# A change to a kernel

A Trainium2 kernel in Tile. Each change is traced through the code before it is run; then its result is given, and at the end why.

## The inputs

From the reference program:

~~~python
kernel_name = 'mk_gnn_ffn_d4_gnn_r16_c24d12'
~~~

The reference program's inputs, by name, type and shape:

~~~text
x: float32 [3125, 256]
src: int32 [53125]
dst: int32 [53125]
edge_attr_64: float32 [53125, 64]
edge_weight: float32 [53125]
L0_gnn_W: float32 [256, 256]
L0_gnn_b: float32 [256]
L0_gnn_a_src: float32 [1, 8, 32]
L0_gnn_a_trg: float32 [1, 8, 32]
L0_ffn_Wr: float32 [256, 8]
L0_ffn_br: float32 [8]
L0_ffn_W1: float32 [8, 256, 512]
L0_ffn_b1: float32 [8, 512]
L0_ffn_W2: float32 [8, 512, 256]
L0_ffn_b2: float32 [8, 256]
L0_ffn_gamma: float32 [256]
L0_ffn_beta: float32 [256]
L1_gnn_weight: float32 [256, 256]
L1_ffn_router_w1: float32 [256, 128]
L1_ffn_router_b1: float32 [128]
L1_ffn_router_w2: float32 [128, 6]
L1_ffn_router_b2: float32 [6]
L1_ffn_expert_w1: float32 [6, 256, 256]
L1_ffn_expert_b1: float32 [6, 256]
L1_ffn_expert_w2: float32 [6, 256, 256]
L1_ffn_expert_b2: float32 [6, 256]
L1_ffn_expert_w3: float32 [6, 256, 256]
L1_ffn_expert_b3: float32 [6, 256]
L2_gnn_W1: float32 [256, 256]
L2_gnn_b1: float32 [256]
L2_gnn_W2: float32 [256, 256]
L2_gnn_b2: float32 [256]
L2_gnn_W3: float32 [256, 256]
L2_gnn_b3: float32 [256]
L2_ffn_router_w: float32 [32, 256]
L2_ffn_router_b: float32 [32]
L2_ffn_W1: float32 [32, 256, 64]
L2_ffn_b1: float32 [32, 64]
L2_ffn_W2: float32 [32, 64, 256]
L2_ffn_b2: float32 [32, 256]
L3_gnn_W1: float32 [320, 256]
L3_gnn_b1: float32 [256]
L3_gnn_W2: float32 [256, 256]
L3_gnn_b2: float32 [256]
L3_gnn_Wg: float32 [320, 256]
L3_gnn_bg: float32 [256]
L3_gnn_gamma: float32 [256]
L3_gnn_beta: float32 [256]
L3_ffn_gamma: float32 [256]
L3_ffn_beta: float32 [256]
L3_ffn_Wr: float32 [256, 8]
L3_ffn_br: float32 [8]
L3_ffn_W1: float32 [8, 256, 512]
L3_ffn_b1: float32 [8, 512]
L3_ffn_W2: float32 [8, 512, 256]
L3_ffn_b2: float32 [8, 256]
~~~

## The kernel

This version passes the check below. Parts that the changes do not touch are left out, as marked.

~~~python
import itertools
from contextlib import ExitStack, contextmanager
import concourse.bass as bass
import concourse.tile as tile
from concourse import bass_isa, mybir
from concourse._compat import with_exitstack
from concourse.masks import make_identity
F32 = mybir.dt.float32
I32 = mybir.dt.int32
BF16 = mybir.dt.bfloat16
F32R = mybir.dt.float32r
AF = mybir.ActivationFunctionType
ALU = mybir.AluOpType
AX = mybir.AxisListType
P = 128
N = 3125
NB = 25
LAST = N - (NB - 1) * P
NPAD = P * NB
D = 256
KD = D // P
# ... lines 22 to 28 left out
NW = T3 // CW
# ... lines 30 to 34 left out
EPS = 1e-5
GROUPS = [(g, min(4, NB - g)) for g in range(0, NB, 4)]
SLACK = 511
PANEL = P * NB * P
def nodes(b):
    return LAST if b == NB - 1 else P
# ... lines 41 to 43 left out
def gnn_ffn_kernel(ctx: ExitStack, tc: tile.TileContext, a: dict, out: bass.AP):
    nc = tc.nc
    V, S, PE, G = nc.vector, nc.scalar, nc.tensor, nc.gpsimd
    dram = ctx.enter_context(tc.tile_pool(name="dram", bufs=1, space=bass.MemoryType.DRAM))
    keep = ctx.enter_context(tc.tile_pool(name="keep", bufs=1))
# ... lines 49 to 57 left out
    def banks(n, sums=0):
        with ExitStack() as es:
            pools = [es.enter_context(tc.tile_pool(name=f"psum{len(psum)}{i}", bufs=k, space=bass.MemoryType.PSUM))
                     for i, k in enumerate((n, sums)) if k]
            psum.append(pools)
            yield Reuse(pools)
            psum.pop()
    def bank(name):
        return psum[-1][0].tile([P, 512], F32, tag="bank", name=name)
    def sum_bank(name):
        return psum[-1][1].tile([P, 512], F32, tag="sums", name=name)
# ... lines 69 to 77 left out
        nc.sync.dma_start(t, bass.AP(tensor=vec.tensor, offset=vec.offset, ap=[[0, P], [1, n]]))
# ... lines 79 to 86 left out
    xl = keep.tile([P, NB, D], F32, name="xl")
    xT = keep.tile([P, KD, NPAD], F32, name="xT")
# ... lines 89 to 94 left out
    before = keep.tile([P, P], F32, name="before")
    V.memset(before, 1.0)
    G.affine_select(out=before, in_=before, pattern=[[-1, P]], compare_op=ALU.is_gt, fill=0.0, base=0,
                    channel_multiplier=1)
# ... lines 99 to 101 left out
    G.iota(pcol, pattern=[[0, 1]], base=0, channel_multiplier=1, allow_small_or_imprecise_dtypes=True)
    iota_m = keep.tile([P, 32], F32, name="iota_m")
    G.iota(iota_m, pattern=[[1, 32]], base=-64, channel_multiplier=0, allow_small_or_imprecise_dtypes=True)
    src_i = keep.tile([P, T], I32, name="src_i")
    nc.sync.dma_start(src_i, a["src_c"])
    dcol = keep.tile([P, T], F32, name="dcol")
    sidx = keep.tile([P, T], I32, name="sidx")
    dinv = keep.tile([P, NB], F32, name="dinv")
    rows_d = dram.tile([2, EPAD], F32, name="rows_d")
    adj = dram.tile([NB * PANEL + P, 2], F32, name="adj")
    acc0 = [dram.tile([NPAD + P, MW], F32, name=f"acc0_{k}") for k in range(NACC)]
    acc3 = [dram.tile([NPAD + P, D], F32, name=f"acc3_{k}") for k in range(NACC)]
# ... lines 114 to 118 left out
    def same_target(pool, rows, j, t):
        m = pool.tile([P, P], F32, name="same")
        V.tensor_scalar(m, rows[:, j * P : (j + 1) * P], dcol[:, t : t + 1], None, op0=ALU.is_equal)
        return m
    def stats(pool, src, g, n, eps=EPS):
        mv = pool.tile([P, 4, 2], F32, name="mv")
        for i in range(n):
            st = pool.tile([P, 6], F32, name="bnst")
            V.bn_stats(st, src[:, g + i, :])
            V.bn_aggr(mv[:, i, :], st)
        V.tensor_scalar_add(mv[:, :n, 1], mv[:, :n, 1], eps)
        S.activation(mv[:, :n, 1], mv[:, :n, 1], AF.Sqrt)
        V.reciprocal(mv[:, :n, 1], mv[:, :n, 1])
        return mv
    def normed(dst, src, mv, i):
        V.tensor_scalar(dst, src, mv[:, i, 0:1], mv[:, i, 1:2], op0=ALU.subtract, op1=ALU.mult)
    def turn(src, dstT, g, n):
        for k in range(KD):
            p = bank("turn")
# ... lines 138 to 150 stand in the diff
    def softmax(pool, v, nb, e, name):
        m = pool.tile([P, nb], F32, name=f"{name}_m")
        V.tensor_reduce(m, v, axis=AX.X, op=ALU.max)
        o = pool.tile([P, nb, e], F32, name=f"{name}_o")
        V.tensor_tensor(o, v, m[:, :, None].to_broadcast([P, nb, e]), op=ALU.subtract)
        S.activation(o, o, AF.Exp)
        s = pool.tile([P, nb], F32, name=f"{name}_s")
        V.tensor_reduce(s, o, axis=AX.X, op=ALU.add)
# ... lines 159 to 161 left out
    def first_max(pool, v, nb, e, name):
        m = pool.tile([P, nb], F32, name=f"{name}_m")
        V.tensor_reduce(m, v, axis=AX.X, op=ALU.max)
        oh = pool.tile([P, nb, e], F32, name=f"{name}_oh")
        at = iota_m[:, None, :e].to_broadcast([P, nb, e])
        V.tensor_tensor(oh, v, m[:, :, None].to_broadcast([P, nb, e]), op=ALU.is_equal)
        V.tensor_tensor(oh, oh, at, op=ALU.mult)
        i = pool.tile([P, nb], F32, name=f"{name}_i")
        V.tensor_reduce(i, oh, axis=AX.X, op=ALU.min)
        V.tensor_tensor(oh, at, i[:, :, None].to_broadcast([P, nb, e]), op=ALU.is_equal)
        return m, oh
    def top2(pool, v, nb, e, name):
# ... lines 174 to 180 left out
        V.tensor_tensor(w2, m2, m1, op=ALU.subtract)
        S.activation(w2, w2, AF.Exp)
# ... lines 183 to 185 left out
        V.tensor_tensor(w2, w2, w1, op=ALU.mult)
# ... lines 187 to 224 left out
    def gather(dst, table, idx):
        return G.indirect_dma_start(out=dst, out_offset=None, in_=table,
                             in_offset=bass.IndirectOffsetOnAxis(ap=idx, axis=0)).ins
    def scatter_add(table, idx, src):
        return G.indirect_dma_start(out=table, out_offset=bass.IndirectOffsetOnAxis(ap=idx, axis=0), in_=src,
                             in_offset=None, compute_op=ALU.add).ins
# ... lines 231 to 239 left out
        for v, by, to in ((src, float(P - NB * P * P), e), (dst, float(PANEL - P), q)):
# ... lines 241 to 244 left out
        V.tensor_tensor(q, q, dst, op=ALU.add)
        V.tensor_tensor(e, e, q, op=ALU.add)
    def edges_and_gat():
        with ExitStack() as es:
# ... lines 249 to 255 left out
            with tc.tile_pool(name="zeros", bufs=1) as zp:
# ... lines 257 to 283 left out
                with tc.tile_pool(name="proj", bufs=3) as pp:
                    hst = pool.tile([P, 2, NB, HEADS], F32, name="hst")
                    t0_v = t0.rearrange("(b p) d -> p b d", p=P)
                    for b in range(NB):
# ... lines 288 to 292 left out
                        for w, vec in ((0, as_all), (1, at_all)):
                            pr = pp.tile([P, D], F32, name="pr")
                            V.tensor_tensor(pr, hp, vec, op=ALU.mult)
                            V.tensor_reduce(hst[:, w, b, :], pr.rearrange("p (h f) -> p h f", h=HEADS),
                                            axis=AX.X, op=ALU.add)
                for w, t in ((0, hs_d), (1, ht_d)):
                    nc.sync.dma_start(t.rearrange("(b p) h -> p b h", p=P), hst[:, w])
            with tc.tile_pool(name="prep", bufs=2) as pp, tc.tile_pool(name="prep1", bufs=1) as p1:
# ... lines 301 to 339 left out
            with tc.tile_pool(name="attn", bufs=1) as ap:
# ... lines 341 to 359 left out
            with tc.tile_pool(name="msg", bufs=4) as mp, tc.tile_pool(name="msgr", bufs=2) as rp:
# ... lines 361 to 377 left out
        with tc.tile_pool(name="l0end", bufs=3) as pool:
# ... lines 379 to 393 left out
    def ffn0(step=None):
# ... lines 395 to 397 left out
        with tc.tile_pool(name="f0", bufs=1) as pool, tc.tile_pool(name="f0w", bufs=2) as wp:
# ... lines 399 to 437 left out
            for i, (oh, wt) in enumerate(chosen):
# ... lines 439 to 442 left out
                at = pool.tile([P, 1], I32, name=f"at{i}")
# ... lines 444 to 450 left out
            for g, n in GROUPS:
                c = n * P
                hT = wp.tile([P, 2, FB, 512], F32, name="hT")
                for i in range(2):
                    for f in range(FB):
                        hidden(hT[:, i, f, :c], AF.Gelu, [w1[:, i, k, f * P : (f + 1) * P] for k in range(KD)],
                               [xT[:, k, g * P : g * P + c] for k in range(KD)], c, b1c[:, i, f : f + 1])
# ... lines 458 to 460 left out
                for j in range(n):
# ... lines 462 to 466 left out
                    V.tensor_tensor(z[:, j, :], z[:, j, :], xl[:, g + j, :], op=ALU.add)
                    if step:
                        step()
                mv = stats(wp, z, 0, n)
                for j in range(n):
                    normed(z[:, j, :], z[:, j, :], mv, j)
                    V.tensor_tensor(z[:, j, :], z[:, j, :], gamma, op=ALU.mult)
                    V.tensor_tensor(z[:, j, :], z[:, j, :], beta, op=ALU.add)
                    r = nodes(g + j)
                    V.tensor_tensor(x[:r, g + j, :], x[:r, g + j, :], z[:r, j, :], op=ALU.add)
    def gnn1(table=adj, plane=1, step=None):
        norm_x()
        with tc.tile_pool(name="g1", bufs=1) as pool, tc.tile_pool(name="g1p", bufs=3) as pp:
            w = load_k(pool, a["L1_gnn_weight"], D, "w")
            xw = pool.tile([P, NB, D], F32, name="xw")
            for b in range(NB):
                p = bank("xw")
                times(p[:, :D], xT, b, w, slice(0, D))
                move(xw[:, b, :], p[:, :D])
# ... lines 486 to 494 stand in the diff
    def zero_slots(zero):
        w = zero.shape[1] // D * D
        flat = xs.rearrange("(p b) d -> p (b d)", p=P)
# ... lines 498 to 501 left out
    class Stream:
        def __init__(self, steps, blocks=STREAM):
            self.steps, self.left, self.active = steps, list(blocks), []
        def complete(self, b):
            if self.left and b == sum(self.left[0]) - 1:
                self.active.append(self.steps(*self.left.pop(0)))
        def step(self, most=9):
            self.active = [it for i, it in enumerate(self.active) if i >= most or next(it, self) is not self]
        def rest(self, most=9):
            for b in range(NB):
                self.complete(b)
            while self.active:
                self.step(most)
    class Routed:
        def __init__(self, pool, E, k, size, packed, own):
            self.E, self.k, self.size, self.packed, self.own = E, k, size, packed, own
            self.groups = (N * k + E * (size - 1)) // size
            n_routed[0] += 1
            self.name = f"slots{n_routed[0]}"
# ... lines 521 to 524 left out
            self.run_ = pool.tile([P, E], F32, name="run")
            self.base = pool.tile([P, E], F32, name="base")
            V.tensor_scalar(self.base, iota_w[:, :E], float(CAP if own else 0), None, op0=ALU.mult)
            V.tensor_copy(self.run_, self.base)
            self.marks = [pool.tile([P, NB, E], F32, name=f"marks{i}") for i in range(k)]
            self.slot = [pool.tile([P, NB], F32, name=f"slot{i}") for i in range(k)]
            self.sent = [pool.tile([P, NB], I32, name=f"sent{i}") for i in range(k)]
            self.back = [pool.tile([P, NB], I32, name=f"back{i}") for i in range(k)] if own else self.sent
            self.n, self.end, self.excl = (pool.tile([P, E], F32, name=f"groups{i}") for i in range(3))
# ... lines 534 to 539 stand in the diff
                    out=xs, out_offset=bass.IndirectOffsetOnAxis(ap=at[: nodes(b), b : b + 1], axis=0),
                    in_=xl[: nodes(b), b, :], in_offset=None).ins
                tc.declare_no_dep(ins, group=self.name, reason="no two tokens have one slot")
                tc.add_to_no_dep_group(self.name, ins)
        def place(self, pool, g, n):
# ... lines 545 to 553 left out
            for i, w in enumerate((self.all_ones, self.upto)):
                PE.matmul(part(i), w[: nodes(g)], both[: nodes(g)], start=True, stop=True)
# ... lines 556 to 561 left out
            V.tensor_tensor(place, place, part(1), op=ALU.subtract)
            for m, f, at in zip(self.marks, self.slot, self.sent):
                t = pool.tile([P, 4, E], F32, name="here")
                V.tensor_tensor(t[:, :n], place, m[:, g : g + n, :], op=ALU.mult)
                V.tensor_reduce(f[:, g : g + n], t[:, :n], axis=AX.X, op=ALU.add)
                if self.own:
                    V.tensor_copy(at[:, g : g + n], f[:, g : g + n])
            if self.own:
                for b in range(g, g + n):
                    self.send(b)
        def in_groups(self):
            for m, f, at in zip(self.marks, self.slot, self.back):
# ... lines 574 to 576 left out
                V.tensor_copy(at, f)
        def count(self, pool):
# ... lines 579 to 583 left out
            V.tensor_tensor(count, self.run_, self.base, op=ALU.subtract)
# ... lines 585 to 587 left out
            V.tensor_tensor(more, count[:, :, None].to_broadcast([P, E, J]),
                            iota_w[:, None, :J].to_broadcast([P, E, J]), op=ALU.is_gt)
            V.tensor_reduce(self.n, more, axis=AX.X, op=ALU.add)
            V.tensor_tensor_scan(self.end, self.all_ones[:, :E], self.n, 0.0, op0=ALU.mult, op1=ALU.add)
            V.tensor_tensor(self.excl, self.end, self.n, op=ALU.subtract)
            V.scalar_tensor_tensor(self.base, self.excl, float(size), self.base, op0=ALU.mult, op1=ALU.subtract)
            if not self.own:
                self.in_groups()
            V.tensor_tensor(past, iota_w[:, :NG, None].to_broadcast([P, NG, E]),
                            self.end[:, None, :].to_broadcast([P, NG, E]), op=ALU.is_ge)
            V.tensor_reduce(self.owner, past, axis=AX.X, op=ALU.add)
            V.tensor_scalar(self.owner, self.owner, float(E - 1), None, op0=ALU.min)
            V.tensor_scalar(f, self.owner, float(P), pcol, op0=ALU.mult, op1=ALU.add)
            V.tensor_copy(self.rows, f)
            if self.own:
                V.tensor_tensor(past, past, self.n[:, None, :].to_broadcast([P, NG, E]), op=ALU.mult)
                V.tensor_reduce(self.near, past, axis=AX.X, op=ALU.add)
                V.tensor_tensor(self.near, iota_w[:, :NG], self.near, op=ALU.subtract)
                V.tensor_scalar(self.near, self.near, float(CAP // size - 1), float(size // 2), op0=ALU.min,
                                op1=ALU.mult)
                V.scalar_tensor_tensor(f, self.owner, float(CAP // 2), self.near, op0=ALU.mult, op1=ALU.add)
# ... lines 609 to 614 stand in the diff
                y = pool.tile([P, D], F32, name=f"back{i}", bufs=6)
                gather(y[: nodes(b)], ys[: self.groups * self.size, :], at[: nodes(b), b : b + 1])
                out.append(y)
            return out
        def run(self, pool, ahead, stages, compute):
            n = 2 * P // self.size
            rows = "(p j) d -> p j d" if n == 1 else "(j p) d -> p j d"
# ... lines 622 to 624 left out
            def slots(t, s):
                return t[s * 2 * P : (s + 1) * 2 * P, :].rearrange(rows, p=P)
            def bring(s):
                ws[s] = []
                for q in range(s * n, s * n + n):
                    w = pool.tile([P, self.packed.shape[1]], F32, name="packed", bufs=n * (ahead + stages + 1))
                    gather(w, self.packed, self.rows[:, q : q + 1])
                    ws[s].append(w)
            def come(s):
                xg = pool.tile([P, 2, D], F32, name="xg", bufs=ahead + 1)
                if self.own:
                    gather(xg.rearrange("p j d -> p (j d)"), xs.rearrange("(r j) d -> r (j d)", j=2),
                           self.first[:, s : s + 1])
# ... lines 638 to 647 stand in the diff
                    self.send(b)
            for s in range(steps + ahead + stages):
                if s < steps:
# ... lines 651 to 654 left out
                if 0 <= r < steps:
                    xg = loaded.pop(r)
                    p = bank("turn")
# ... lines 658 to 662 left out
                    move(xg_t.rearrange("p k c -> p (k c)"), p)
                    turned[r] = xg_t
                r = s - ahead
# ... lines 666 to 671 stand in the diff
            normed(xl[:, g + i, :], x[:, g + i, :], mv, i)
    def turn_steps(g, n):
        for k in range(KD):
            p = bank("turn")
            for i in range(n):
# ... lines 677 to 688 stand in the diff
            self.weights = [pool.tile([P, NB], F32, name=f"share{i}") for i in range(2)]
        def take(self, pool, lg, g, n, E):
            for i, (m, w) in enumerate(top2(pool, lg, n, E, f"top{n}")):
                V.tensor_copy(self.routed.marks[i][:, g : g + n, :], m)
                V.tensor_copy(self.weights[i][:, g : g + n], w)
    class Experts1:
        E = 6
        def __init__(self, es):
            self.pool = pool = es.enter_context(tc.tile_pool(name="f1", bufs=1))
# ... lines 698 to 701 left out
            self.routed = Routed(pool, self.E, 2, 2 * P, a["L1_ffn_packed"], True)
            self.top = TopTwo(pool, self.routed)
# ... lines 704 to 706 left out
        def steps(self, g, n):
# ... lines 708 to 713 left out
            for k in range(KD):
                PE.matmul(p[:, :c], self.rw1[:, k, :], xT[:, k, g * P : g * P + c], start=(k == 0), stop=(k == KD - 1))
# ... lines 716 to 722 left out
            yield
            lg = wp.tile([P, n, E], F32, name=f"lg{n}")
            V.tensor_tensor(lg, p[:, : n * E].rearrange("p (b e) -> p b e", e=E),
# ... lines 726 to 732 stand in the diff
                    w = w[0]
                    at = 3 * KD * D
                    for i in range(2):
                        h = wp.tile([P, KD, 2 * P], F32, name=f"h{i}")
                        for m in range(KD):
                            hidden(h[:, m, :], AF.Relu,
                                   [w[:, (i * KD + k) * D + m * P : (i * KD + k) * D + (m + 1) * P]
                                    for k in range(KD)], [src[:, k, :] for k in range(KD)], 2 * P, w[:, at : at + 1])
                            at += 1
                        src = h
                        yield
                    p = bank("y")
                    for j in range(2):
                        for k in range(KD):
                            PE.matmul(p[:, j * D : (j + 1) * D], src[:, k, j * P : (j + 1) * P],
                                      w[:, (2 * KD + k) * D : (2 * KD + k + 1) * D], start=(k == 0),
                                      stop=(k == KD - 1))
# ... lines 750 to 756 stand in the diff
            ws = [load_k(pool, a[f"L2_gnn_W{i}_T"], D, f"w{i}") for i in (1, 2, 3)]
            bs = [load(pool, a[f"L2_gnn_b{i}_c"], [P, KD], f"b{i}") for i in (1, 2)]
            b3 = row_to_all(pool, a["L2_gnn_b3"], D, "b3")
            dinv_r = pool.tile([P, NPAD], F32, name="dinv_r")
            for g, n in GROUPS:
# ... lines 762 to 766 left out
            hT = xT
            for layer in range(3):
                for b in range(NB):
# ... lines 770 to 773 left out
                    else:
                        S.mul(src[:, b, :], p[:, :D], dinv[:, b : b + 1])
                if layer < 2:
                    def done(k, g, n, p):
                        cols = slice(g * P, (g + n) * P)
                        z = zp.tile([P, 512], F32, name="z")
                        V.tensor_tensor(z[:, : n * P], p, dinv_r[:, cols], op=ALU.mult)
                        S.activation(xT[:, k, cols], z[:, : n * P], AF.Relu, bias=bs[layer][:, k : k + 1])
                    with tc.tile_pool(name="g2pT", bufs=3) as pp:
                        by_target_T(pp, src, table, 0, done)
                else:
                    def done(b, p):
                        z = zp.tile([P, D], F32, name="z3")
                        V.scalar_tensor_tensor(z, p, dinv[:, b : b + 1], b3, op0=ALU.mult, op1=ALU.add)
                        V.tensor_tensor(x[: nodes(b), b, :], z[: nodes(b)], x[: nodes(b), b, :], op=ALU.add)
                    with tc.tile_pool(name="g2p", bufs=2) as pp:
                        by_target(pp, src, table, 0, done)
    class Experts2:
# ... lines 792 to 816 left out
        def run(self):
            H = self.H
            with tc.tile_pool(name="f2w", bufs=2) as wp:
                hs = []
                for i in range(3):
                    h = self.pool.tile([P, 2, P], F32, name=f"hs{i}")
                    V.memset(h[H : 2 * H], 1.0)
                    hs.append(h)
                self.routed.count(wp)
                turns = itertools.count()
                def compute(src, ws, yg):
                    h = hs[next(turns) % 3]
                    p = bank("hidden")
                    for j, w in enumerate(ws):
                        for k in range(KD):
                            PE.matmul(p[:H, j * P : (j + 1) * P], w[:, k * H : (k + 1) * H],
                                      src[:, k, j * P : (j + 1) * P], start=(k == 0), stop=(k == KD - 1))
                        S.activation(h[:H, j, :], p[:H, j * P : (j + 1) * P], AF.Relu,
                                     bias=w[:H, KD * H + D : KD * H + D + 1])
                    yield
                    p = bank("y")
                    for j, w in enumerate(ws):
                        PE.matmul(p[:, j * D : (j + 1) * D], h[: H + 1, j, :], w[: H + 1, KD * H : KD * H + D],
                                  start=True, stop=True)
                    V.tensor_scalar_max(yg.rearrange("p j d -> p (j d)"), p, 0.0)
                self.routed.run(wp, 5, 2, compute)
                for b in range(NB):
                    y, = self.routed.fetch(wp, b)
                    r = nodes(b)
                    V.tensor_tensor(x[:r, b, :], x[:r, b, :], y[:r], op=ALU.add)
    def gnn3():
        DE = 64
        norm_x()
        table = dram.tile([NPAD, 2 * D], F32, name="t3")
        with tc.tile_pool(name="g3", bufs=1) as pool, tc.tile_pool(name="g3w", bufs=4) as wp, \
                tc.tile_pool(name="g3r", bufs=2) as rp:
# ... lines 853 to 855 left out
            for i, (wn, bn) in enumerate((("L3_gnn_W1", "L3_gnn_b1"), ("L3_gnn_Wg", "L3_gnn_bg"))):
                cols = slice(i * D, (i + 1) * D)
# ... lines 858 to 865 left out
            rows = table.rearrange("(b p) c -> p b c", p=P)
# ... lines 867 to 872 left out
            for c in range(-(-T3 // CT)):
                drow = index_rows(rp, 0, c, "drow3")
                for j0 in range(0, min(CT, T3 - c * CT), 4):
                    t0 = c * CT + j0
                    at = wp.tile([DE, 4 * P], F32, name="at")
# ... lines 878 to 909 left out
            with tc.tile_pool(name="g3e", bufs=2) as ep:
                for g, n in GROUPS:
                    total = sum_tables(ep, acc3, D, g, n)
                    V.tensor_tensor(total[:, :n], total[:, :n], xl[:, g : g + n, :], op=ALU.add)
                    mv = stats(ep, total, 0, n)
# ... lines 915 to 921 left out
    class Experts3:
        E, F = 8, 512
        def __init__(self, es):
            self.pool = pool = es.enter_context(tc.tile_pool(name="f3", bufs=1))
# ... lines 926 to 929 left out
            self.routed = Routed(pool, self.E, 2, 2 * P, a["L3_ffn_packed"], True)
            self.top = TopTwo(pool, self.routed)
# ... lines 932 to 934 left out
        def steps(self, g, n):
# ... lines 936 to 938 left out
            mv = stats(wp, xl, g, n)
            for i in range(n):
                z = xl[:, g + i, :]
                normed(z, z, mv, i)
            yield
            z = xl[:, g : g + n, :]
# ... lines 945 to 950 left out
            for j in range(n):
                times(p[:, j * E : (j + 1) * E], xT, g + j, self.wr, slice(0, E))
            yield
            lg = wp.tile([P, n, E], F32, name=f"lg{n}")
            V.tensor_tensor(lg, p[:, : n * E].rearrange("p (b e) -> p b e", e=E),
# ... lines 956 to 962 stand in the diff
                def compute(src, w, yg):
                    w = w[0]
                    w2, b1 = KD * F, KD * F + FB * D
                    h = wp.tile([P, FB, 2 * P], F32, name="h")
                    for f in range(FB):
                        hidden(h[:, f, :], AF.Gelu, [w[:, k * F + f * P : k * F + (f + 1) * P] for k in range(KD)],
                               [src[:, k, :] for k in range(KD)], 2 * P, w[:, b1 + f : b1 + f + 1])
                    yield
                    p = bank("y")
                    for j in range(2):
                        for f in range(FB):
                            PE.matmul(p[:, j * D : (j + 1) * D], h[:, f, j * P : (j + 1) * P],
                                      w[:, w2 + f * D : w2 + (f + 1) * D], start=(f == 0), stop=(f == FB - 1))
# ... lines 976 to 982 stand in the diff
        with banks(8):
            norm_x()
        table = dram.tile([NPAD, 2 * D], F32, name="t3w")
        with ExitStack() as es:
# ... lines 987 to 989 left out
            ep = work.enter_context(tc.tile_pool(name="v3e", bufs=1))
# ... lines 991 to 993 left out
            for i, (wn, bn) in enumerate((("L3_gnn_W1", "L3_gnn_b1"), ("L3_gnn_Wg", "L3_gnn_bg"))):
                cols = slice(i * D, (i + 1) * D)
                nc.sync.dma_start(wx[:, :, cols], a[wn][:D, :].rearrange("(k p) c -> p k c", p=P))
                nc.sync.dma_start(we[:, cols], a[wn][D:, :])
                v = a[bn]
                nc.sync.dma_start(b_all[:, cols], bass.AP(tensor=v.tensor, offset=v.offset, ap=[[0, P], [1, D]]))
# ... lines 1000 to 1003 left out
            rows = table.rearrange("(b p) c -> p b c", p=P)
            with banks(8):
                for b in range(NB):
                    p = bank("node")
                    times(p, xT, b, wx, slice(0, 2 * D))
                    nd = wp.tile([P, 2, D], F32, name="gate", bufs=4).rearrange("p j d -> p (j d)")
                    V.tensor_tensor(nd, p, b_all, op=ALU.add)
                    nc.sync.dma_start(rows[:, b, :], nd)
            two = lambda ap: ap.rearrange("p (j c) -> p j c", j=2)
            def enter(g):
                at = wp.tile([DE, GT * P], F32, name="at", bufs=4)
                nc.sync.dma_start(at, a["edge_attr_T"][:, g * GT * P : (g + 1) * GT * P])
# ... lines 1016 to 1067 left out
            def finish(g, n):
# ... lines 1069 to 1072 left out
                mv = stats(ep, total, 0, n)
# ... lines 1074 to 1088 left out
            with banks(2) as beside_banks, banks(4, 2):
                entered, ready = {}, {}
                for g in range(T3 // GT + 2):
# ... lines 1092 to 1097 left out
                    if g >= 2:
                        add_up(g - 2, ready.pop(g - 2))
# ... lines 1100 to 1102 left out
    def gnn1_pairs(stream, w, steps):
        norm_x()
        SB = 5
        with tc.tile_pool(name="v1", bufs=1) as pool, tc.tile_pool(name="v1p", bufs=9) as pp, \
                tc.tile_pool(name="v1n", bufs=3) as np_:
            xw = pool.tile([P, NB, D], F32, name="xw")
            scaled = None
            for b in range(NB):
                p = bank("xw")
                times(p[:, :D], xT, b, w, slice(0, D))
                scaled = move(xw[:, b, :], p[:, :D]) or scaled
            view = adj2[: NB * PANEL, :].rearrange("(b p s d) c -> b p s (d c)", b=NB, p=P, s=NB)
            for b in range(NB):
# ... lines 1116 to 1118 left out
                for c in range(0, NB, SB):
                    piece = pp.tile([P, SB, P, 2], F32, name="piece")
                    ins = nc.sync.dma_start(piece.rearrange("p s d c -> p s (d c)"), view[b, :, c : c + SB, :]).ins
                    tc.add_to_no_dep_group("reads", ins)
                    behind(S.copy(number[:, c : c + SB, :], piece[:, :, :, 0]).ins, scaled, "the pieces come late")
# ... lines 1124 to 1127 left out
                        stream.step()
                r = nodes(b)
                V.tensor_tensor(x[:r, b, :], p[:r, :D], x[:r, b, :], op=ALU.add)
                stream.complete(b)
# ... lines 1132 to 1138 stand in the diff
            b3 = row_to_all(pool, a["L2_gnn_b3"], D, "b3")
            src = pool.tile([P, NB, 2, D], F32R, name="src2")
            def products(layer):
                for b in range(NB):
                    p = bank("hw")
                    times(p[:, :D], xT, b, ws[layer], slice(0, D))
                    S.mul(src[:, b, 0, :], p[:, :D], dinv[:, b : b + 1])
                    V.scalar_tensor_tensor(src[:, b, 1, :], p[:, :D], dinv[:, b : b + 1], src[:, b, 0, :].bitcast(F32),
                                           op0=ALU.mult, op1=ALU.subtract)
            SB = 5
            view = adj_n.rearrange("(b p s d) c -> b p s (d c)", b=NB, p=P, s=NB)
            with tc.tile_pool(name="v2pT", bufs=3) as pp:
                dinv_r = xl.rearrange("p b d -> p (b d)")[:, :NPAD]
                for g, n in GROUPS:
# ... lines 1153 to 1157 left out
                for layer in range(2):
                    products(layer)
                    for g, n in GROUPS:
# ... lines 1161 to 1174 left out
                        cols = slice(g * P, (g + n) * P)
# ... lines 1176 to 1180 left out
            with tc.tile_pool(name="v2p", bufs=2) as pp:
# ... lines 1182 to 1205 left out
    SPANS = (12, 9, 7, 4)
# ... lines 1207 to 1234 left out
        nc.sync.dma_start(bass.AP(tensor=adj2.tensor, offset=adj2.offset,
                                  ap=[[2 * (NB * P + 1), P], [2 * (PANEL + P), NB], [1, 1]]), one)
    def behind(ins, other, reason):
        tc.add_manual_dep(ins, other.name,
                          mybir.DependencyInfo(mybir.DependencyClass.NoSync, mybir.DependencyReason.DATA),
                          reason=reason)
    last_gather, last_flush, n_put = [None], [None], [0]
    EARLY = 32
    def put(t):
        n = LAST3 if t == T3 - 1 else P
        ins = G.indirect_dma_start(out=adj2, out_offset=bass.IndirectOffsetOnAxis(ap=pair_i[:n, t : t + 1], axis=0),
                                   in_=both_w[:n, t, :], in_offset=None).ins
        tc.declare_no_dep(ins, group="pairs", reason="no two edges have one entry")
        tc.add_to_no_dep_group("pairs", ins)
        tc.declare_no_dep(ins, group="reads", reason="what was read has no target of this edge")
        n_put[0] += 1
        behind(ins, (last_gather if t < EARLY else last_flush)[0], "behind the attention")
    def pairs(keep1, pool):
        Q, L, HL = T3 // 4, 4 * P, 2 * P
        def row(name, vec, first, n):
# ... lines 1255 to 1263 left out
        V.scalar_tensor_tensor(key, di, float(NPAD), si, op0=ALU.mult, op1=ALU.add)
# ... lines 1265 to 1284 left out
        first = keep1.tile([Q, L], F32, name="pair_f")
        V.tensor_scalar(first, number, 1024.0, None, op0=ALU.is_lt)
        loop = keep1.tile([Q, L], F32, name="pair_l")
        V.tensor_tensor(loop, di[:, mid], si[:, mid], op=ALU.is_equal)
        V.scalar_tensor_tensor(number, number, 1.0, loop, op0=ALU.add, op1=ALU.add)
# ... lines 1290 to 1293 left out
        own = loop
        G.iota(own, pattern=[[1, L]], base=NB * PANEL, channel_multiplier=L, allow_small_or_imprecise_dtypes=True)
        V.tensor_tensor(df, df, own, op=ALU.subtract)
        V.tensor_tensor(df, df, first, op=ALU.mult)
        V.tensor_tensor(df, df, own, op=ALU.add)
        yield
        for v, to in ((df, pair_i), (number, both_w[:, :, 0]), (w, both_w[:, :, 1])):
# ... lines 1301 to 1309 left out
    def gat_windows(zero, one):
# ... lines 1311 to 1313 left out
        with ExitStack() as es:
# ... lines 1315 to 1318 left out
            top = pool.tile([P, NW + 1], F32, name="top")
# ... lines 1320 to 1327 left out
            small = es.enter_context(tc.tile_pool(name="v0s", bufs=3))
            with banks(8):
                norm_x()
                with tc.tile_pool(name="v0p", bufs=1) as wp, tc.tile_pool(name="v0h", bufs=4) as pp:
# ... lines 1332 to 1348 left out
                    rows = table.rearrange("(b p) c -> p b c", p=P)
# ... lines 1350 to 1377 left out
            fixed = es.enter_context(tc.tile_pool(name="v0f", bufs=1, space=bass.MemoryType.PSUM))
# ... lines 1379 to 1382 left out
            weights = fixed.tile([P, 2, P], F32, name="weights")
# ... lines 1384 to 1435 left out
            run = [top[:, NW:]]
            def close(g, c0, n):
# ... lines 1438 to 1441 left out
                scale = small.tile([P, 12], F32, name="scale")
# ... lines 1443 to 1457 left out
                def fold(b, n):
                    part = big.tile([P, 4, MW], F32, name="part0", bufs=2)
                    nc.sync.dma_start(part[:, :n], acc0[g][b * P : (b + n) * P, :].rearrange("(b p) w -> p b w", p=P))
                    at = slice(b, b + n)
# ... lines 1462 to 1478 left out
            first = [sum(SPANS[:i]) for i in range(len(SPANS))]
            zeros = itertools.chain(zero_sums(zero), zero_pairs(zero))
            with tc.tile_pool(name="v0n", bufs=1) as near, banks(3, 2), \
                    tc.tile_pool(name="v0v", bufs=1, space=bass.MemoryType.PSUM) as vals:
# ... lines 1483 to 1512 left out
    iota_w = keep.tile([P, P], F32, name="iota_w")
    G.iota(iota_w, pattern=[[1, P]], base=0, channel_multiplier=0, allow_small_or_imprecise_dtypes=True)
# ... lines 1515 to 1520 left out
    with tc.tile_pool(name="win", bufs=1) as pool, banks(4):
# ... lines 1522 to 1540 left out
        V.tensor_scalar(wrow, low, pcol, None, op0=ALU.add)
# ... lines 1542 to 1549 left out
        V.tensor_scalar(early, early, 12582912.0, 12582912.0, op0=ALU.add, op1=ALU.subtract)
        V.tensor_scalar(early, early, float(P), None, op0=ALU.mult)
        V.tensor_tensor(early, low[:1], early, op=ALU.is_lt)
        off = pool.tile([1, 1], F32, name="off")
        V.tensor_reduce(off, early, axis=AX.X, op=ALU.max)
        later = pool.tile([P, T3], I32, name="later")
        nc.sync.dma_start(later, a["dst_s"])
        again = pool.tile([P, T3], F32, name="again")
        V.tensor_tensor(again, di, later, op=ALU.is_equal)
        met = pool.tile([P, 1], F32, name="met")
        V.tensor_reduce(met, again, axis=AX.X, op=ALU.add)
# ... lines 1561 to 1566 left out
        V.tensor_tensor(both[:, 0:1], both[:, 0:1], both[:, 1:2], op=ALU.subtract)
        V.tensor_tensor(both[:, 0:1], both[:, 0:1], off, op=ALU.subtract)
        V.tensor_scalar(flag, both[:, 0:1], 0.0, None, op0=ALU.max)
    fits = nc.values_load(flag[0:1, 0:1], min_val=0, max_val=NW)
    with tc.If(fits == NW) as cmp, ExitStack() as first_experts:
        both_w = first_experts.enter_context(tc.tile_pool(name="both", bufs=1)).tile([P, T3, 2], F32, name="both_w")
        f1 = Experts1(first_experts)
        w_sums = load_k(f1.pool, a["L1_gnn_weight"], D, "w_sums")
        with tc.tile_pool(name="adj1", bufs=1) as keep1:
            zero = keep1.tile([P, NB * P // 2], F32, name="zero0")
            V.memset(zero, 0.0)
            one = keep1.tile([P, NB], F32, name="one0")
            V.memset(one, 1.0)
            gat_windows(zero, one)
            slots = zero_slots(zero)
            steps = (put(t) for t in range(T3))
            some(steps, (last_chunk(0) + 1) * CW)
            with banks(8):
                ffn0(lambda: some(slots, 1))
        f1.work(first_experts)
# ... lines 1587 to 1593 stand in the diff
            f2.work(es)
            gnn2_split(f2.stream)
            f2.stream.rest()
            f2.run()
        with ExitStack() as es:
# ... lines 1599 to 1608 stand in the diff
                gnn()
                with ExitStack() as es:
                    f = experts(es)
# ... lines 1612 to 1620 stand in the diff
    def columns(v):
        v = v.reshape(*v.shape[:-1], -1, P)
        return np.moveaxis(v, -1, 0)
    src, dst, loops = a.pop("src"), a.pop("dst"), np.arange(N, dtype=np.int32)
# ... lines 1625 to 1641 left out
    weight = a.pop("edge_weight")
    a["weight_n"] = np.pad(weight, (NEAR, T3 * P - NE + NEAR))
    a["weight_c"] = np.concatenate([weight, np.zeros(EPAD - NE, weight.dtype)]).reshape(T, P).T
    attr = a.pop("edge_attr_64")
    a["edge_attr_T"] = np.concatenate([attr, np.zeros((T3 * P - NE, attr.shape[1]), attr.dtype)]).T
    for name in ("L0_ffn_b1", "L2_gnn_b1", "L2_gnn_b2"):
        a[name + "_c"] = columns(a.pop(name))
    def packed(*parts):
        cols = [v.reshape(v.shape[0], -1, P, v.shape[-1]).swapaxes(1, 2).reshape(v.shape[0] * P, -1) for v in parts]
        return np.concatenate(cols, axis=1)
    def every(v):
        return np.repeat(v[:, None, :], P, axis=1)
    def rows(v):
# ... lines 1655 to 1678 left out
~~~

## The check

Each version is built for the chip and then run in the instruction-level simulator with its race detector on. The run must end, and the outputs must be finite and agree with the reference within bounds. A version can fail by a data race, a semaphore race, a deadlock, NaN or inf, wrong values, a read of memory that it has not written, or a refusal by the build. The simulator fills memory that was never written with NaN and refuses most reads of bytes that still belong to an earlier tile. Tile gives a tile its slot at its first write; tiles of one tag take their slots in the order in which the code first writes them, while other ready work may be reordered; a deadlock over slots is found when the kernel is built. The race detector takes semaphore waits and drains, with what follows from them, as order. Queue order serves between TensorE's matmuls and transposes, except in the row-tile case below; on another engine it does not order a compute instruction's write after an earlier compute instruction's read, whatever the distance. It also counts as data races, when nothing orders them, two engines on one PSUM bank and 32-partition quadrant, reads included; two matmuls from different row tiles of one tiling mode into one bank and quadrant; and two Pool instructions in which different Q7 cores both read or both write the same 16 partitions, the cores being counted from each operand's start partition. A wait on an engine's compute instruction covers its earlier compute instructions. Most reads of SBUF or PSUM bytes last written under another tensor's name are refused, padding included.

## Change 1, to the kernel above

~~~diff
--- before.py
+++ after.py
@@ -138,13 +138,15 @@
             for i in range(n):
                 PE.transpose(p[:, i * P : (i + 1) * P], src[:, g + i, k * P : (k + 1) * P], ident)
             move(dstT[:, k, g * P : (g + n) * P], p[:, : n * P])
+    def norm_group(pool, g, n):
+        mv = stats(pool, x, g, n)
+        for i in range(n):
+            normed(xl[:, g + i, :], x[:, g + i, :], mv, i)
+        turn(xl, xT, g, n)
     def norm_x():
         with tc.tile_pool(name="norm", bufs=3) as pool:
             for g, n in GROUPS:
-                mv = stats(pool, x, g, n)
-                for i in range(n):
-                    normed(xl[:, g + i, :], x[:, g + i, :], mv, i)
-                turn(xl, xT, g, n)
+                norm_group(pool, g, n)
     def times(p, lhsT, b, w, cols):
         for k in range(KD):
             PE.matmul(p, lhsT[:, k, b * P : (b + 1) * P], w[:, k, cols], start=(k == 0), stop=(k == KD - 1))
@@ -486,9 +488,14 @@
             by_target(pp, xw, table, plane,
                       lambda b, p: V.tensor_tensor(x[: nodes(b), b, :], p[: nodes(b)], x[: nodes(b), b, :],
                                                    op=ALU.add), step)
+    def put_out(g, n):
+        r = nodes(g)
+        nc.sync.dma_start(out[g * P : g * P + n * r, :].rearrange("(b p) d -> p b d", p=r), x[:r, g : g + n, :])
     CAP = -(-N // (2 * P)) * 2 * P
     xs = dram.tile([8 * CAP, D], F32, name="xs")
     ys = dram.tile([8192, D], F32, name="ys")
+    COLS = 64
+    yt = dram.tile([2 * NPAD + COLS * P, D], F32, name="yt")
     n_routed = [0]
     STREAM = ((0, 4), (4, 4), (8, 4), (12, 4), (16, 3), (19, 3), (22, 2), (24, 1))
     STREAM3 = ((0, 4), (4, 4), (8, 4), (12, 4), (16, 4), (20, 2), (22, 1), (23, 1), (24, 1))
@@ -534,6 +541,13 @@
             self.owner, self.near, self.f = (pool.tile([P, self.groups], F32, name=f"of{i}") for i in range(3))
             self.rows = pool.tile([P, self.groups], I32, name="rows")
             self.first = pool.tile([P, self.groups], I32, name="first")
+            if own:
+                self.token = pool.tile([P, 2, NB], F32, name="token")
+                G.iota(self.token, pattern=[[NPAD, 2], [P, NB]], base=0, channel_multiplier=1,
+                       allow_small_or_imprecise_dtypes=True)
+                self.spare_rows = pool.tile([P, COLS], F32, name="spare_rows")
+                G.iota(self.spare_rows, pattern=[[P, COLS]], base=2 * NPAD, channel_multiplier=1,
+                       allow_small_or_imprecise_dtypes=True)
         def send(self, b):
             for at in self.sent:
                 ins = G.indirect_dma_start(
@@ -609,6 +623,38 @@
                 V.tensor_scalar(f, f, pcol, None, op0=ALU.add)
                 V.tensor_copy(self.first, f)
                 self.in_groups()
+        def tokens(self, pool):
+            self.row = pool.tile([P, COLS], I32, name="row", bufs=1)
+            row_f = pool.tile([P, 2, COLS], F32, name="row_f", bufs=1)
+            p = sum_bank("rows")
+            halves, cols = [], []
+            for i, f in enumerate(self.slot):
+                u, r, h = (pool.tile([P, NB], F32, name=f"{v}_of{i}", bufs=1) for v in "urh")
+                V.tensor_scalar(r, f, 1.0 / (2 * P), -0.499, op0=ALU.mult, op1=ALU.add)
+                V.tensor_scalar(r, r, 12582912.0, 12582912.0, op0=ALU.add, op1=ALU.subtract)
+                V.scalar_tensor_tensor(u, r, -2.0 * P, f, op0=ALU.mult, op1=ALU.add)
+                V.tensor_scalar(h, u, 0.5, -0.25, op0=ALU.mult, op1=ALU.add)
+                V.tensor_scalar(h, h, 12582912.0, 12582912.0, op0=ALU.add, op1=ALU.subtract)
+                V.scalar_tensor_tensor(u, h, -2.0, u, op0=ALU.mult, op1=ALU.add)
+                V.scalar_tensor_tensor(u, r, 2.0, u, op0=ALU.mult, op1=ALU.add)
+                halves.append(h)
+                cols.append(u)
+            yield
+            for b in range(NB):
+                n = nodes(b)
+                for i in range(2):
+                    at = pool.tile([P, P], F32, name="at_p", bufs=2)
+                    V.tensor_scalar(at, iota_w, halves[i][:, b : b + 1], None, op0=ALU.is_equal)
+                    to = pool.tile([P, 2, COLS], F32, name="at_q", bufs=2)
+                    V.tensor_scalar(to[:, 0], iota_w[:, :COLS], cols[i][:, b : b + 1], None, op0=ALU.is_equal)
+                    S.activation(to[:, 1], to[:, 0], AF.Copy, scale=self.token[:, i, b : b + 1])
+                    PE.matmul(p[:, : 2 * COLS], at[:n], to[:n].rearrange("p w c -> p (w c)"),
+                              start=(b == 0 and i == 0), stop=(b == NB - 1 and i == 1))
+                if b % 4 == 3:
+                    yield
+            V.tensor_scalar(row_f[:, 0], p[:, :COLS], -1.0, 1.0, op0=ALU.mult, op1=ALU.add)
+            V.tensor_tensor(row_f[:, 0], row_f[:, 0], self.spare_rows, op=ALU.mult)
+            V.tensor_tensor(self.row, row_f[:, 0], p[:, COLS : 2 * COLS], op=ALU.add)
         def fetch(self, pool, b):
             out = []
             for i, at in enumerate(self.back):
@@ -638,10 +684,24 @@
                 else:
                     nc.sync.dma_start(xg, slots(xs, s))
                 loaded[s] = xg
+            rows_of = self.tokens(pool) if self.own else iter(())
+            made = []
             def group(r):
-                yg = pool.tile([P, 2, D], F32, name="yg", bufs=3)
+                yg = pool.tile([P, 2, D], F32, name="yg", bufs=7 if self.own else 3)
                 yield from compute(turned.pop(r), ws.pop(r), yg)
-                nc.sync.dma_start(slots(ys, r), yg)
+                if self.own:
+                    made.append((r, yg))
+                else:
+                    nc.sync.dma_start(slots(ys, r), yg)
+            def to_tokens():
+                while made:
+                    r, yg = made.pop(0)
+                    for j in range(2):
+                        at = self.row[:, 2 * r + j : 2 * r + j + 1]
+                        ins = G.indirect_dma_start(out=yt, out_offset=bass.IndirectOffsetOnAxis(ap=at, axis=0),
+                                                   in_=yg[:, j], in_offset=None).ins
+                        tc.declare_no_dep(ins, group=self.name + "t", reason="no two slots have one row")
+                        tc.add_to_no_dep_group(self.name + "t", ins)
             if not self.own:
                 bring(0)
                 for b in range(NB):
@@ -666,6 +726,8 @@
                 if 0 <= r < steps:
                     active.append(group(r))
                 active = [it for it in reversed([it for it in reversed(active) if next(it, self) is not self])]
+                if next(rows_of, self) is self:
+                    to_tokens()
     def norm_blocks(pool, g, n):
         mv = stats(pool, x, g, n)
         for i in range(n):
@@ -677,12 +739,18 @@
                 PE.transpose(p[:, i * P : (i + 1) * P], xl[:, g + i, k * P : (k + 1) * P], ident)
             yield
             move(xT[:, k, g * P : (g + n) * P], p[:, : n * P])
-    def add_back(pool, routed, weights):
-        for b in range(NB):
-            for y, w in zip(routed.fetch(pool, b), weights):
-                r = nodes(b)
-                xb = x[:r, b, :]
-                V.scalar_tensor_tensor(xb, y[:r], w[:r, b : b + 1], xb, op0=ALU.mult, op1=ALU.add)
+    def add_back(pool, weights, then):
+        for g, n in GROUPS:
+            for i, w in enumerate(weights):
+                y = pool.tile([P, 4, D], F32, name=f"back{i}", bufs=1)
+                first = i * NPAD + g * P
+                r = nodes(g)
+                nc.sync.dma_start(y[:r, :n], yt[first : first + n * r, :].rearrange("(b p) d -> p b d", p=r))
+                for b in range(g, g + n):
+                    r = nodes(b)
+                    xb = x[:r, b, :]
+                    V.scalar_tensor_tensor(xb, y[:r, b - g], w[:r, b : b + 1], xb, op0=ALU.mult, op1=ALU.add)
+            then(g, n)
     class TopTwo:
         def __init__(self, pool, routed):
             self.routed = routed
@@ -726,7 +794,7 @@
                             self.rb2[:, None, :].to_broadcast([P, n, E]), op=ALU.add)
             self.top.take(wp, softmax(wp, lg, n, E, f"sm{n}"), g, n, E)
             yield from self.routed.place(wp, g, n)
-        def run(self):
+        def run(self, then=lambda g, n: None):
             with tc.tile_pool(name="f1w", bufs=3) as wp:
                 self.routed.count(wp)
                 def compute(src, w, yg):
@@ -750,7 +818,7 @@
                     V.tensor_tensor(yg, p.rearrange("p (j d) -> p j d", j=2),
                                     w[:, None, at : at + D].to_broadcast([P, 2, D]), op=ALU.add)
                 self.routed.run(wp, 3, 3, compute)
-                add_back(wp, self.routed, self.top.weights)
+                add_back(wp, self.top.weights, then)
     def gnn2(table=adj):
         norm_x()
         with tc.tile_pool(name="g2", bufs=1) as pool, tc.tile_pool(name="g2z", bufs=3) as zp:
@@ -956,7 +1024,7 @@
                             self.br[:, None, :].to_broadcast([P, n, E]), op=ALU.add)
             self.top.take(wp, lg, g, n, E)
             yield from self.routed.place(wp, g, n)
-        def run(self):
+        def run(self, then=lambda g, n: None):
             F, FB = self.F, self.F // P
             with tc.tile_pool(name="f3w", bufs=3) as wp:
                 self.routed.count(wp)
@@ -976,7 +1044,7 @@
                     V.tensor_tensor(yg, p.rearrange("p (j d) -> p j d", j=2),
                                     w[:, None, b1 + FB : b1 + FB + D].to_broadcast([P, 2, D]), op=ALU.add)
                 self.routed.run(wp, 3, 2, compute)
-                add_back(wp, self.routed, self.top.weights)
+                add_back(wp, self.top.weights, then)
     def gnn3_windows(experts):
         DE = 64
         GT = 4
@@ -1132,7 +1200,6 @@
                 nc.scalar.dma_start(adj_n[b * PANEL : (b + 1) * PANEL, :].rearrange("(p f) c -> p (f c)", p=P),
                                     number.rearrange("p s d -> p (s d)"))
     def gnn2_split(stream):
-        norm_x()
         with tc.tile_pool(name="v2", bufs=1) as pool, tc.tile_pool(name="v2z", bufs=3) as zp:
             ws = [load_k(pool, a[f"L2_gnn_W{i}_T"], D, f"w{i}") for i in (1, 2, 3)]
             bs = [load(pool, a[f"L2_gnn_b{i}_c"], [P, KD], f"b{i}") for i in (1, 2)]
@@ -1587,7 +1654,8 @@
         with banks(8):
             gnn1_pairs(f1.stream, w_sums, steps)
             f1.stream.rest()
-            f1.run()
+        with banks(7, 1), tc.tile_pool(name="norm2", bufs=3) as norm_pool:
+            f1.run(lambda g, n: norm_group(norm_pool, g, n))
         first_experts.close()
         with banks(8), ExitStack() as es:
             f2 = Experts2(es)
@@ -1599,10 +1667,10 @@
             f3 = Experts3(es)
             f3.work(es)
             gnn3_windows(f3)
-            with banks(8):
-                f3.run()
+            with banks(7, 1):
+                f3.run(put_out)
     with cmp.Else():
-        with banks(8):
+        with banks(7, 1):
             edges_and_gat()
             ffn0()
             for gnn, experts in ((gnn1, Experts1), (gnn2, Experts2), (gnn3, Experts3)):
@@ -1612,9 +1680,8 @@
                     f.work(es)
                     f.stream.rest()
                     f.run()
-    for g, n in GROUPS:
-        r = nodes(g)
-        nc.sync.dma_start(out[g * P : g * P + n * r, :].rearrange("(b p) d -> p b d", p=r), x[:r, g : g + n, :])
+            for g, n in GROUPS:
+                put_out(g, n)
 def laid_out(inputs):
     import numpy as np
     a = {k: np.asarray(v) for k, v in inputs.items()}
~~~

### Trace

1. The hunks in order.
- `norm_group` is split out of `norm_x`; same reads of `x`, writes of `xl`, `xT`.
- `put_out(g, n)` wraps the output DMA; new DRAM tile `yt`, `2*3200 + 64*128 = 14592` rows.
- `Routed` with `own`: new `token` [P,2,25] and `spare_rows` [P,64], two Pool iotas.
- `tokens`: new generator; tags `row`, `row_f`, `u/r/h_of{i}`, `at_p`, `at_q`; one PSUM tile of tag "sums".
- `run`: `yg` gets 7 slots when `own`; finished groups wait in `made`; `to_tokens` scatters to `yt`.
- `add_back`: plain DMA from `yt` into `back{i}` [P,4,D], bufs=1, then `then(g, n)`.
- `Experts1.run`, `Experts3.run` take `then`.
- `gnn2_split` loses `norm_x()`; `f1.run` calls `norm_group` from pool "norm2".
- `banks(8)` becomes `banks(7, 1)` in three places; output DMAs move into both branches.

2. Slot arithmetic. After `count`, `in_groups()` has run for `own`; its lines 574 to 576 are left out, but `V.tensor_copy(at, f)` fills `back`, which indexed `ys`, so `f = self.slot` is the packed slot. `r = f/256 - 0.499`, rounded: f=0 gives -0.499→0; f=255 gives 0.497→0; f=256 gives 0.501→1. So r = f//256 and u = f%256. `h = u*0.5 - 0.25`: u=0→0, u=1 gives 0.25→0, u=2 gives 0.75→1, u=255 gives 127.25→127. Column = 2r + u%2. With size 256, `n = 2*P // size = 1` and rows are `"(p j) d -> p j d"`: slot = s*256 + 2p + j. That matches partition h and column `2 * r + j` in `to_tokens`.

3. Column range. Experts1: (6250 + 6*255)//256 = 30 groups, columns to 59. Experts3: (6250 + 8*255)//256 = 8290//256 = 32, columns to 63, which `COLS = 64` just holds; 32*256 = 8192 agrees with `ys`.

4. The matmul. `at[:n]` is [n,128], `to[:n]` is [n,128], output `p[:, :128]`: 50 matmuls, `start` only at b=0, i=0. The bank has its own tag "sums", so no `start=True` from "turn", "hidden" or "y" clears its bits; the Trainium skill, "PSUM — Partial Sum Buffer", confines that clearing to the one bank holding the output. For b=24, n=53: rows 53 and up are excluded. `at` and `to` are computed on all 128 partitions from `slot[:, 24]`, which `place` writes with `f[:, g : g + n]` on every partition. All 50 operands start at partition 0 and write all 128 output partitions; the K=53 pair uses a smaller row extent from the same tile position, not a second row tile. Values reach at most 6399 plus one-hot ones, exact in fp32 with one nonzero term per element.

5. Operand legality. `S.activation(..., AF.Copy, scale=self.token[...])`: the Trainium skill, "ScalarE: Activation LUTs", allows scale as a per-partition pointer; the printed `S.mul(src[:, b, :], p[:, :D], dinv[:, b : b + 1])` also multiplies by a pointer. How the builder treats Copy with a pointer scale, the Trainium skill does not say. The final `tensor_tensor` has one PSUM input and writes I32 to SBUF from values under 2^24. Both readers of `p` are VectorE, after the last matmul. The iotas write separate tiles on all 128 partitions, each core its own 16, like the neighbouring `pcol` and `iota_m`; no Pool instruction reads them.

6. Row values. Filled slot: count 1, so `(1-count)*spare = 0` and row = i*3200 + 128b + p. Empty slot: row = 6400 + 128c + p, at most 6400 + 63*128 + 127 = 14591, the last row of `yt`. Rows are unique in each scatter and across scatters. Whatever an empty slot holds lands in spare rows that `add_back` never reads.

7. Does `yg` run out of slots before `row` exists? `next(rows_of)` runs once per trip s. Yields: s=0 (after the halves), then b=3, 7, 11, 15, 19, 23 at s=1 to 6; s=7 finishes b=24, writes `row`, and calls `to_tokens()` at its end. Experts1 has ahead=3 and two yields: group 0 starts at s=3, writes `yg` at s=5; groups 0, 1, 2 are held at s=7, three of 7 slots. Experts3 has one yield: group 0 writes at s=4, groups 0 to 3 are held, four of 7. Even allocation at the `tile()` call would give five (s=3 to 7). No cycle. `row_f` and `row` do not depend on any `yg`.

8. Are all groups scattered? The loop runs `steps + ahead + stages` trips. Experts1: last group starts at s = steps+2, ends at steps+4, last trip steps+5. Experts3: starts at steps+2, ends at steps+3, last trip steps+4. `to_tokens()` runs after every trip from s=7, and an exhausted generator keeps returning `self`.

9. `add_back` reads. g=0, i=0: rows 0 to 511; g=20, i=1: 3200+2560 = 5760 to 6271; g=24: n=1, r=53, rows 3072 to 3124 and 6272 to 6324. `GROUPS` ends in (24,1), so `r = nodes(g)` is 128 for all four-block groups. Every row read belongs to a real token and choice, written once per layer. `y[:r, b - g]` reads only what the DMA wrote. Weight i pairs with `slot[i]` through `marks[i]`, as before.

10. Order on `yt`. The no-dep group `self.name + "t"` holds only the scatters; the `add_back` DMA is outside it, so it depends on them. Layer 3's scatters carry another group name, hence follow layer 1's reads and writes. One question remains: does the reader wait on every member of the group? `xs` has this form in `send`/`come` with `declare_no_dep` and `add_to_no_dep_group`; the tracker's rule is not printed. The read after scatter rests on that membership.

11. The moved norm. `norm_group` writes `xl[:, g+i]` after that group's `x` update. The old readers of `xl` are the `turn_steps` transposes and the `send` scatters, tracked on the tile. `xT` is read in `steps` earlier; `run` uses `xg_t`. `gnn2_split` now finds `xT` complete, all seven groups done; it overwrites `xl` as `dinv_r` afterwards, following the `turn` transposes by tile tracking. `gnn2` in the Else branch keeps its own `norm_x()`.

12. PSUM. 7+1 = 8 banks. Tag "bank" now has 7 slots. In `run` a "turn" tile is filled and moved out within one trip, "y" is written and evacuated with no yield between, so few are held. How many banks `by_target_T` and `edges_and_gat` hold at once is in lines left out. In the Else branch "sums" is taken twice, the first released after `row` is written.

13. SBUF growth per partition in `run`: `yg` 4 more × 2 KiB = 8 KiB; `back` 2×4 KiB against 2×6×1 KiB before, 4 KiB less; `at_p`, `at_q` 2 KiB; `row`, `row_f`, u/r/h about 1.5 KiB; `token`, `spare_rows` 0.5 KiB; "norm2" under 1 KiB. About 8 KiB net. For Experts3, `packed` has 6 slots of over 9 KiB; the total cannot be formed from the printed lines.

14. Output. In the If branch `put_out` follows both weighted adds of each group; the Else branch writes all groups after the loop. Both cover rows 0 to 3124.

15. Weighing. No fault is certain from the printed lines. Possible, in order met: a build refusal over space (step 13) or the pointer scale on Copy (step 5), a slot deadlock with 7 banks in the Else branch, then a race on `yt`. The riskiest new access is the `add_back` read of `yt` after the scatters; it is closed by `tc.add_to_no_dep_group(self.name + "t", ins)` naming only the scatters. The forecast is a pass.

Verdict before the run: it passes the check (chance of passing: 66 in 100).

### Result

The version passed the check. It also gave the right result on a Trainium2 chip.

## Why change 1 passed

A near version produced NaN or inf:

~~~text
NonfiniteError: yt_102 has 19200 nan elements, 58.59375%
~~~

From that version to this one:

~~~diff
--- before.py
+++ after.py
@@ -745,5 +745,6 @@
                 y = pool.tile([P, 4, D], F32, name=f"back{i}", bufs=1)
                 first = i * NPAD + g * P
-                nc.sync.dma_start(y[:, :n], yt[first : first + n * P, :].rearrange("(b p) d -> p b d", p=P))
+                r = nodes(g)
+                nc.sync.dma_start(y[:r, :n], yt[first : first + n * r, :].rearrange("(b p) d -> p b d", p=r))
                 for b in range(g, g + n):
                     r = nodes(b)
~~~

`to_tokens` writes `yt` only at the rows in `self.row`: `i * NPAD + token` for a filled slot, a spare row from 6400 up for an empty one. The matmul in `tokens` takes `at[:n]` and `to[:n]` with `n = nodes(b)`, so only tokens 0 to 3124 get a row. Rows 3125 to 3199 and 6325 to 6399 are never written.

The tight place is the load in `add_back` for the last group, (24, 1). There `r = nodes(g)` is 53, and `yt[first : first + n * r, :]` reads rows 3072 to 3124 and 6272 to 6324, all written.

The near version read `yt[first : first + n * P, :]`: 128 rows of 256, or 32768 elements. Of these, 75 rows are unwritten, 75 × 256 = 19200, and 19200 / 32768 = 58.59375%, as the message gives for `yt_102`. The message names no instruction, but the load in `add_back` is the only read of `yt`, and only its last group meets unwritten rows; i = 0 and i = 1 give the same count, so which of the two stopped the run is not shown.

The rule comes from the check and the message: unwritten memory holds NaN, and the run stops on it. The sum takes only `y[:r, b - g]`, so by the code those rows never reach `x`. The near version on a chip: not run.

The trace in hindsight. Step 9 decided it: for g = 24 it found r = 53 and rows 3072 to 3124 and 6272 to 6324, each a real token's. Steps 4 and 6 supplied the set of written rows.

Step 2 rested on left-out lines of `in_groups`, step 10 on an unprinted tracker rule, step 12 on left-out bank use, and step 13 formed no total.

The result settles the build doubts: space, the pointer scale on `AF.Copy`, and slot deadlock with 7 banks. It shows no race on `yt` and right values in the branch that ran. Which branch ran is not shown, so values and races in the other stay open.

To carry over. When an indirect gather limited to `nodes(b)` rows is replaced by a plain DMA from a scatter-filled DRAM table padded to `NPAD`, list the rows the scatters write and check that the last, partial block's load stops at the last written row.
